# A change to a kernel

A Trainium2 kernel in raw Bass. Each change is traced through the code before it is run; then its result is given, and at the end why.

## The inputs

From the reference program:

~~~python
kernel_name = 'mk_decoder_postln_d1_seqx_r4_9c9e71'
~~~

The reference program's inputs, by name, type and shape:

~~~text
x: float32 [4, 512, 1024]
ctx_4096: float32 [4, 1601, 1024]
L0_attn_w_down: float32 [128, 1024]
L0_attn_b_down: float32 [128]
L0_attn_w_up: float32 [1024, 128]
L0_attn_b_up: float32 [1024]
L0_attn_gate1: float32 []
L0_attn_hy_in_w: float32 [552, 128]
L0_attn_hy_conv_w: float32 [288, 1, 7]
L0_attn_hy_conv_b: float32 [288]
L0_attn_hy_dt_bias: float32 [4]
L0_attn_hy_A_log: float32 [4]
L0_attn_hy_D: float32 [4]
L0_attn_hy_fcD_w: float32 [4, 256]
L0_attn_hy_norm_w: float32 [256]
L0_attn_hy_out_w: float32 [128, 256]
L0_xattn_Wq_d: float32 [1024, 128]
L0_xattn_W_qk: float32 [128, 1024]
L0_xattn_Wkv_d: float32 [1024, 64]
L0_xattn_Wv_u: float32 [64, 1024]
L0_ffn_gate_w: int32 [1024, 3584]
L0_ffn_gate_z: int32 [8, 3584]
L0_ffn_gate_s: float32 [8, 3584]
L0_ffn_up_w: int32 [1024, 3584]
L0_ffn_up_z: int32 [8, 3584]
L0_ffn_up_s: float32 [8, 3584]
L0_ffn_down_w: int32 [3584, 1024]
L0_ffn_down_z: int32 [28, 1024]
L0_ffn_down_s: float32 [28, 1024]
~~~

## The kernel

This version passes the check below. Parts that the changes do not touch are left out, as marked.

~~~python
import concourse.bass as bass
from concourse import mybir
from contextlib import ExitStack
F32 = mybir.dt.float32
F32R = mybir.dt.float32r
I32 = mybir.dt.int32
ALU = mybir.AluOpType
ACT = mybir.ActivationFunctionType
AX = mybir.AxisListType.X
P = 128
L, NB = 4, 512
TOK = L * NB
HID = 1024
KC = HID // P
QT = NB // P
# ... lines 16 to 19 left out
RING = 4
INTER = 3584
NKV = 1601
LAT = 64
# ... lines 24 to 57 left out
def mixer(nc, d, ctxT, wkv_in, wqd_in, wqk_in, wv_in, kvd, cq, ident, shared, x1):
    with ExitStack() as ctx:
        def sb(name, shape, dt=F32):
            return ctx.enter_context(nc.sbuf_tensor(name, shape, dt))
        def sem(name):
            return ctx.enter_context(nc.semaphore("a_" + name))
        T, V, S, G, Q = nc.tensor, nc.vector, nc.scalar, nc.gpsimd, nc.sync
        small, small_late = sem("small"), sem("small_late")
        xin = [sem(f"xin{k}") for k in range(L + 1)]
        xres, stored = [sem(f"xres{k}") for k in range(RING)], [sem(f"out{k}") for k in range(RING)]
# ... lines 68 to 143 left out
        def sync():
# ... lines 145 to 192 left out
            for r in range(RING):
                Q.wait_ge(stored[r], NT // RING * 16)
# ... lines 195 to 197 left out
        def tensor():
# ... lines 199 to 248 left out
            def turn(i, n):
                b = OUTS[n]
                for z in range(2):
# ... lines 252 to 257 left out
                    elif z:
# ... lines 259 to 266 left out
            def project_out(i, n):
# ... lines 268 to 270 left out
                elif n == 0:
# ... lines 272 to 360 left out
        def scalar():
# ... lines 362 to 468 left out
            def normalise(t):
                r = t % RING
                if t >= RING:
                    S.wait_ge(stored[r], 16 * (t // RING))
# ... lines 473 to 475 left out
                S.dma_start(x1[t * P:(t + 1) * P, :], xo[:, r, :]).then_inc(stored[r], 16)
# ... lines 477 to 502 left out
        def vector():
# ... lines 504 to 536 left out
            for i in range(2):
# ... lines 538 to 627 left out
                for k in range(QT):
                    weights(k)
                    mix(k, {2: (0, 1), 3: (2,)}.get(k, ()))
# ... lines 631 to 645 left out
                V.wait_ge(s_bup, t + 1)
                V.wait_ge(s_up, t + 1)
                for k in range(2):
                    sl = slice(k * 512, (k + 1) * 512)
                    V.scalar_tensor_tensor(out=xr[:, r, sl], in0=xr[:, r, sl], scalar=2.0, in1=ps[2 * (t % 2) + k][:, :],
                                           op0=ALU.mult, op1=ALU.add).then_inc(s_res, 1)
                for k in range(2):
                    V.wait_ge(s_res, 2 * t + k + 1)
                    own(V.bn_stats(stats[:, r, k, :], xr[:, r, k * 512:(k + 1) * 512]))
                V.wait_ge(s_own, n)
                if t >= RING:
                    V.wait_ge(s_out, t - RING + 1)
                own(V.bn_aggr(mv[:, r, :], stats[:, r, :, :].rearrange("p a b -> p (a b)")))
                V.wait_ge(s_own, n)
                V.tensor_scalar(rstd[:, r:r + 1], mv[:, r, 1:2], 1e-5, None, ALU.add).then_inc(s_var, 1)
            def normalise(t):
                r = t % RING
                V.wait_ge(s_std, t + 1)
                own(V.reciprocal(rstd[:, r:r + 1], rstd[:, r:r + 1]))
                V.wait_ge(s_own, n)
                V.tensor_scalar(nmr[:, r:r + 1], mv[:, r, 0:1], rstd[:, r:r + 1], -1.0,
                                ALU.mult, ALU.mult).then_inc(s_nmr, 1)
            for t in range(NT):
                project(t)
                if t:
                    normalise(t - 1)
            normalise(NT - 1)
        def gpsimd():
            G.wait_ge(s_prep, 7)
            def first_weights():
                G.wait_ge(s_mix, 1)
                G.memset(keys["kv"][:, NKV:KPAD], 0.0).then_inc(s_pad, 1)
                G.wait_ge(s_wts, 64)
            for t in range(NT):
                if t == KEYS_AT:
                    first_weights()
                G.wait_ge(xres[t % RING], 16 * (t // RING + 1))
                G.tensor_tensor(xr[:, t % RING, :], xr[:, t % RING, :], bup[:, :], ALU.add).then_inc(s_bup, 1)
        sync()
        tensor()
        scalar()
        vector()
        gpsimd()
        nc.all_engine_barrier()
AXY = mybir.AxisListType.XY
NHEAD = L * HEADS
UNITS = QT
NU = NHEAD * UNITS
PAIRS = 2 * NHEAD
BY_POOL = [(0, 0), (1, 1), (2, 2), (3, 3), (0, 1)]
BY_SCALAR = [(3, 2), (2, 3)]
BY_DMA = [(0, 2), (1, 3), (2, 0), (3, 1), (1, 2), (3, 0), (0, 3), (1, 0), (2, 1)]
SCORE = [[(0, 402, 110), (402, 400, 512)], [(798, 402, 110), (1200, 402, 512)]]
SIDE = [(110, 912, 0, 802), (114, 913, 802, NKV)]
CN_AT = {28: (1, 0), 36: (1, 1), 76: (2, 0), 84: (2, 1), 140: (3, 0), 148: (3, 1)}
KEYS_LOAD = {24: (2, 0), 25: (2, 1), 52: (3, 0), 53: (3, 1)}
# ... lines 702 to 710 stand in the diff
LATENT_AT = 9
OUT_AT = 11
MOVES = 3
# ... lines 714 to 720 stand in the diff
        if k % 8 == 5 and k + 3 < NU:
            out.append(("project", (k + 3) // 4, 0))
        if k % 4 == OUT_AT % 4 and k >= OUT_AT:
            out.append(("output", (k - OUT_AT) // 4, 0))
        if k in CN_AT:
            out.append(("cn", *CN_AT[k]))
        if 1 <= k <= NU:
            out.append(("turn", k - 1, 0))
    return out
def special(k):
    return k in CN_AT or k % 8 == 5 and k + 3 < NU or k % 4 == OUT_AT % 4 and k >= OUT_AT
def attention(nc, d, kvd, cq, ident, shared, raw, wint, x1, x2):
    with ExitStack() as ctx:
        def sb(name, shape, dt=F32):
            return ctx.enter_context(nc.sbuf_tensor(name, shape, dt))
        def sem(name):
            return ctx.enter_context(nc.semaphore("b_" + name))
        T, V, S, G, Q = nc.tensor, nc.vector, nc.scalar, nc.gpsimd, nc.sync
        kin = [sem(f"kin{b}") for b in range(L)]
        yin, stored = [sem("yin0"), sem("yin1")], [sem("stored0"), sem("stored1")]
        s_zero, s_kh0, s_kl0, s_kh, s_kl = (sem(n) for n in ("zero", "kh0", "kl0", "kh", "kl"))
        s_cnp, s_cn = sem("cn_ps"), sem("cn")
        s_q, s_qh, s_ql, s_qf = sem("q"), sem("qh"), sem("ql"), sem("q_kept")
        s_sc, s_nm, s_ex, s_tt = (sem(n) for n in ("scores", "nm", "ex", "turned"))
        s_part = sem("nm_part")
        s_move, s_block, s_cross = [sem("move0"), sem("move1")], sem("block"), sem("cross")
        s_tr, s_pe = sem("tr"), sem("pe")
        s_pv, s_ot, s_sm, s_rd, s_op, s_yo, s_ya = (sem(n) for n in ("pv", "ot", "sm", "rd", "out_ps", "yo", "ya"))
        s_own, s_var, s_std, s_nmr, s_norm, s_norm_act = (sem(n) for n in ("vector_own", "var", "std", "nmr", "norm", "norm_act"))
        s_root = sem("root")
        s_rin, s_sub, s_cast = [sem(f"raw{j}") for j in range(RAW)], sem("sub"), sem("cast")
        s_wout = [sem(f"wint{j}") for j in range(RAW)]
        keys = keys_of(shared)
        wqk, wv, cn, kv = (keys[n] for n in ("wqk", "wv", "cn", "kv"))
        keys_end = KPAD + 2 * HEADS * LAT + L * NKT * LAT
        y0 = sb("b_y0", [P, QT, HID])
        rw = [sb(f"b_rw{j}", [P, HID], I32) for j in range(RAW - 1)]
        rz = [sb(f"b_rz{j}", [P, HID], I32) for j in range(RAW - 1)]
        raw_at = keys_end + NB
        rw.insert(0, shared[:, raw_at:raw_at + HID].bitcast(I32))
        rz.insert(0, shared[:, raw_at + HID:raw_at + 2 * HID].bitcast(I32))
        y = [y0, sb("b_y1", [P, QT, HID])]
        kh = [sb(f"b_kh{j}", [P, KPAD], F32R) for j in range(2)]
        kl = [sb(f"b_kl{j}", [P, KPAD], F32R) for j in range(2)]
        qs = [sb(f"b_qs{j}", [P, 2, NB], F32R) for j in range(2)]
        pr = [sb(f"b_pr{j}", [P, KPAD]) for j in range(2)]
        tn = [sb(f"b_tn{j}", [P, 4, 2, SEG]) for j in range(2)]
        pt = [sb(f"b_pt{j}", [P, 4, 2, SEG]) for j in range(2)]
        pt.append(shared[:, NXC + 2 * NSZ - 8 * SEG:NXC + 2 * NSZ].rearrange("p (a z e) -> p a z e", a=4, z=2))
        pe = [sb(f"b_pe{j}", [P, NKT - NDT, 2, P]) for j in range(3)]
        qf = shared[:, keys_end:keys_end + NB]
        ot = sb("b_ot", [P, NB])
        yo = sb("b_yo", [P, 2, QT, LAT])
        nm = sb("b_nm", [P, 2])
        nm0 = sb("b_nm_first", [P, 2])
        den = sb("b_den", [P, 2, QT, 2])
# ... lines 777 to 789 left out
        AT = {ev: n for n, ev in enumerate(EVENTS)}
# ... lines 791 to 796 left out
        def bank_free(eng, ev):
            if AT[ev]:
# ... lines 799 to 801 left out
                elif kind == "turn":
                    eng.wait_ge(s_pe, g + 1)
                elif kind == "cn":
                    eng.wait_ge(s_cn, 2 * (g - 1) + e + 1)
                else:
                    eng.wait_ge(s_yo, g + 1)
        def sync():
# ... lines 809 to 816 left out
            def load(i):
                n, j = BLOCKS[i]
                if i >= RAW:
                    Q.wait_ge(s_wout[i % RAW], 16 * (i // RAW))
                Q.dma_start(rw[i % RAW][:, :], raw[n + "w"][j, :, :]).then_inc(s_rin[i % RAW], 16)
                if i >= RAW:
                    Q.wait_ge(s_sub, i - RAW + 1)
                Q.dma_start(rz[i % RAW][:, :], raw[n + "z"][j:j + 1, :].broadcast_to([P, HID])).then_inc(s_rin[i % RAW], 16)
            def store(i):
                n, j = BLOCKS[i]
                Q.wait_ge(s_cast, i + 1)
                Q.dma_start(wint[n][j, :, :], rw[i % RAW][:, :].bitcast(F32)).then_inc(s_wout[i % RAW], 16)
            def store_rows(b, q):
                if b < L - 1:
                    Q.wait_ge(s_norm, QT * b + q + 1)
                elif q % 2:
# ... lines 833 to 835 left out
                Q.dma_start(x2_v[b, :, q, :], y[b % 2][:, q, :]).then_inc(stored[b % 2], 16)
            def load_rows(b, q):
                if b >= 2:
                    Q.wait_ge(stored[b % 2], 16 * QT * (b // 2))
                Q.dma_start(y[b % 2][:, q, :], x1_v[b, :, q, :]).then_inc(yin[b % 2], 16)
# ... lines 841 to 845 left out
            for i in range(RAW):
                load(i)
            for b in range(2):
                for q in range(QT):
                    load_rows(b, q)
            def pair(p):
                exchange(p)
                i = block_of(p - 2) if p >= 2 else None
                if i is not None and i + RAW < len(BLOCKS):
                    load(i + RAW)
# ... lines 856 to 862 left out
                b, n = p // (PAIRS // L) - 1, p % (PAIRS // L) - STORE_PAIR
                if b >= 0 and 0 <= n < QT:
                    store_rows(b, n)
                if b >= 0 and b + 2 < L and QT <= n < 2 * QT:
                    load_rows(b + 2, n - QT)
            def late(early):
                for p in range(LATE, PAIRS):
# ... lines 870 to 877 left out
        def tensor():
# ... lines 879 to 888 left out
            def project(g):
# ... lines 890 to 892 left out
                T.matmul(mi[:, :], wqk[:, h:h + 2, :].rearrange("p a e -> p (a e)"), cq[:, b * NB:(b + 1) * NB],
                         start=True, stop=True).then_inc(s_q, 1)
            def scores(u, half):
# ... lines 896 to 904 left out
                if half and u:
                    T.wait_ge(s_ex, 2 * u - 1)
                elif u >= 2:
                    T.wait_ge(s_ex, 2 * u - 2)
                for k0, n, col in SCORE[half]:
                    at = half_at(u, half) + col
                    for z, k in enumerate((kh, kl)):
# ... lines 912 to 933 left out
            def turn(u):
                ev = ("turn", u, 0)
                bank_free(T, ev)
                T.wait_ge(s_ex, 2 * u + 2)
# ... lines 938 to 940 left out
            def output(g):
# ... lines 942 to 948 left out
                ins.then_inc(s_op, 1)
            project(0)
            scores(0, 0)
            for k in range(NU + OUT_AT):
# ... lines 953 to 960 left out
                if k >= WEIGH_AT and (k - WEIGH_AT) // 2 < PAIRS:
# ... lines 962 to 968 left out
        def scalar():
            for half, (lo, hi, k0, k1) in enumerate(SIDE):
                S.copy(kh[0][:, k0:k1], kv[:, k0:k1]).then_inc(s_kh0, 1)
            def project(g):
                S.wait_ge(s_q, g // 2 + 1)
# ... lines 974 to 979 left out
            def exponent(u, half):
# ... lines 981 to 990 left out
                S.activation(pr[u % 2][:, k0:k1], sc[:, at + lo:at + hi], ACT.Exp, bias=nm[:, u % 2:u % 2 + 1],
                             accum_out=den[:, g % 2, q, half:half + 1]).then_inc(s_ex, 1)
# ... lines 993 to 1004 left out
            def out_latent(g):
                S.wait_ge(s_pv, 2 * g + 2)
                if g:
                    S.wait_ge(s_op, g)
# ... lines 1009 to 1013 left out
            for k in range(NU + OUT_AT):
# ... lines 1015 to 1026 left out
                if k % 2 and 3 <= k < 2 * PAIRS + 3:
                    cross((k - 3) // 2)
            def last_rows():
# ... lines 1030 to 1032 left out
            return lambda: std(L - 1), last_rows
        def vector():
# ... lines 1035 to 1058 left out
            def maximum(u):
# ... lines 1060 to 1062 left out
                if u >= 2:
                    V.wait_ge(s_ex, 2 * u - 2)
# ... lines 1065 to 1068 left out
            def turn(u):
                V.wait_ge(s_ex, 2 * u + 2)
# ... lines 1071 to 1073 left out
            def output(g):
                V.wait_ge(s_sm, g + 1)
                V.reciprocal(rd[:, g % 2, :], rd[:, g % 2, :]).then_inc(s_rd, 1)
                V.wait_ge(s_op, g + 1)
# ... lines 1078 to 1080 left out
                V.tensor_tensor(yo[:, g % 2, :, :], mi[:, 0:QT * LAT].rearrange("p (q e) -> p q e", q=QT),
                                rd[:, g % 2, :].unsqueeze(2).broadcast_to([P, QT, LAT]), ALU.mult).then_inc(s_yo, 1)
            def statistics(b, q, c):
                nonlocal own
                if q == 0 and c == 0:
                    V.wait_ge(s_ya, HEADS * (b + 1))
                V.bn_stats(stats[:, q, c, :], y[b % 2][:, q, c * 512:(c + 1) * 512]).then_inc(s_own, 1)
                own += 1
            def variance(b):
                nonlocal own
                V.wait_ge(s_own, own)
                for q in range(QT):
                    ins = V.bn_aggr(mv[:, q, :], stats[:, q, :, :].rearrange("p a b -> p (a b)"))
                ins.then_inc(s_own, 1)
                own += 1
                V.wait_ge(s_own, own)
                if b < L - 1:
                    V.tensor_scalar(var[:, :], mv[:, :, 1], 1e-5, None, ALU.add).then_inc(s_own, 1)
                    own += 1
                else:
                    V.tensor_scalar(rstd[:, :], mv[:, :, 1], 1e-5, None, ALU.add).then_inc(s_var, 1)
            def root_bits():
                nonlocal own
                V.wait_ge(s_own, own)
                V.tensor_single_scalar(rstd[:, :].bitcast(I32), var[:, :].bitcast(I32), 1, ALU.logical_shift_right).then_inc(s_own, 1)
                own += 1
            def root_start():
                V.wait_ge(s_own, own)
                V.tensor_scalar(rstd[:, :].bitcast(I32), rstd[:, :].bitcast(I32), -1.0, float(0x5f3759df),
                                ALU.mult, ALU.add).then_inc(s_var, 1)
            def factors(b):
                nonlocal own
                V.wait_ge(s_std, 1)
                V.reciprocal(rstd[:, :], rstd[:, :]).then_inc(s_own, 1)
                own += 1
                V.wait_ge(s_own, own)
                V.scalar_tensor_tensor(out=nmr[:, :], in0=mv[:, :, 0], scalar=-1.0, in1=rstd[:, :],
                                       op0=ALU.mult, op1=ALU.mult).then_inc(s_nmr, 1)
            def norm_piece(k):
                b, n = k // 64 - 1, k % 64
                if b < 0:
                    return
                if n in LN_SLOTS:
                    statistics(b, *divmod(LN_SLOTS.index(n), 2))
                elif n == LN_VAR:
                    variance(b)
                elif n == LN_VAR + 1:
                    root_bits()
                elif n == LN_VAR + 2:
                    root_start()
            low_keys(0)
            project_first()
            low_keys(1)
            for t in pr:
                ins = V.memset(t[:, NKV:KPAD], 0.0)
            ins.then_inc(s_zero, 1)
            first_maximum(0)
            for k in range(NU + OUT_AT):
                if k < NU:
                    maximum(k)
                if k % 4 == OUT_AT % 4 and k >= OUT_AT:
                    output((k - OUT_AT) // 4)
                if k in CN_AT:
                    keep_latent(*CN_AT[k])
                if 1 <= k <= NU:
                    turn(k - 1)
                if k + 1 < NU:
# ... lines 1148 to 1164 stand in the diff
                    G.wait_ge(s_sc, 2 * UNITS * HEADS * (b - 1))
                G.wait_ge(kin[b], 32)
                G.tensor_copy(kh[b % 2][:, 0:NKV], kv[:, 0:NKV]).then_inc(s_kh, 1)
                G.wait_ge(s_kh, b)
                G.tensor_tensor(kl[b % 2][:, 0:NKV], kv[:, 0:NKV], kh[b % 2][:, 0:NKV].bitcast(F32), ALU.subtract).then_inc(s_kl, 1)
            def blocks(p):
                s = p % 2
                G.wait_ge(s_tt, 2 * p + 2)
                if p >= MOVES:
                    G.wait_ge(s_pv, p - MOVES + 1)
                for n, (a, c) in enumerate(BY_POOL):
                    G.tensor_copy(pt[p % MOVES][32 * c:32 * c + 32, a, :, :], tn[s][32 * a:32 * a + 32, c, :, :]).then_inc(s_block, 1)
                    G.wait_ge(s_block, len(BY_POOL) * p + n + 1)
            def split_queries(g):
                q = qs[g // 2 % 2]
                G.wait_ge(s_qf, g // 2)
                for z, (high, low) in enumerate(((slice(0, LAT), slice(LAT, P)), (slice(LAT, P), slice(0, LAT)))):
                    G.tensor_copy(q[high, z, :], qf[high, :]).then_inc(s_qh, 1)
                    G.wait_ge(s_qh, g + z + 1)
                    G.tensor_tensor(q[low, z, :], qf[high, :], q[high, z, :].bitcast(F32), ALU.subtract).then_inc(s_ql, 1)
                    G.wait_ge(s_ql, g + z + 1)
            def sums(g):
                G.wait_ge(s_ex, (g + 1) * UNITS * 2)
                if g >= 2:
                    G.wait_ge(s_yo, g - 1)
                G.tensor_tensor(rd[:, g % 2, :], den[:, g % 2, :, 0], den[:, g % 2, :, 1], ALU.add).then_inc(s_sm, 1)
            def output(g):
                b, h = g // HEADS, g % HEADS
                if h == 0:
                    G.wait_ge(yin[b % 2], 16 * QT * (b // 2 + 1))
                G.wait_ge(s_yo, g + 1)
                yh = y[b % 2][:, :, h * LAT:(h + 1) * LAT]
                G.tensor_tensor(yh, yh, yo[:, g % 2, :, :], ALU.add).then_inc(s_ya, 1)
            def normalise(b, q):
                G.wait_ge(s_nmr, b + 1)
                G.tensor_scalar(y[b % 2][:, q, :], y[b % 2][:, q, :], rstd[:, q:q + 1], nmr[:, q:q + 1],
                                ALU.mult, ALU.add).then_inc(s_norm, 1)
            def root_step(b, n):
                G.wait_ge(s_var, b + 1)
                done = (4 * ROOT_STEPS + 1) * b + 4 * n
                G.wait_ge(s_root, done)
                G.tensor_tensor(step[:, :], rstd[:, :], rstd[:, :], ALU.mult).then_inc(s_root, 1)
                G.wait_ge(s_root, done + 1)
                G.tensor_tensor(step[:, :], step[:, :], var[:, :], ALU.mult).then_inc(s_root, 1)
                G.wait_ge(s_root, done + 2)
                G.tensor_scalar(step[:, :], step[:, :], -0.5, 1.5, ALU.mult, ALU.add).then_inc(s_root, 1)
                G.wait_ge(s_root, done + 3)
                G.tensor_tensor(rstd[:, :], rstd[:, :], step[:, :], ALU.mult).then_inc(s_root, 1)
            def factors(b):
                G.wait_ge(s_root, (4 * ROOT_STEPS + 1) * (b + 1) - 1)
                G.tensor_tensor(step[:, :], mv[:, :, 0], rstd[:, :], ALU.mult).then_inc(s_root, 1)
                G.wait_ge(s_root, (4 * ROOT_STEPS + 1) * (b + 1))
                G.tensor_scalar(nmr[:, :], step[:, :], -1.0, None, ALU.mult).then_inc(s_nmr, 1)
            def prepare(i):
                G.wait_ge(s_rin[i % RAW], 32 * (i // RAW + 1))
                G.tensor_tensor(rw[i % RAW][:, :], rw[i % RAW][:, :], rz[i % RAW][:, :], ALU.subtract).then_inc(s_sub, 1)
                G.wait_ge(s_sub, i + 1)
                G.tensor_copy(rw[i % RAW][:, :].bitcast(F32R), rw[i % RAW][:, :]).then_inc(s_cast, 1)
            G.wait_ge(s_zero, 2)
            split_keys(1)
            for p in range(PAIRS + 4):
                if p < PAIRS:
                    blocks(p)
                if p % 2 and p < PAIRS:
                    sums(p // 2)
                if p % 2 and p >= 5:
                    output((p - 5) // 2)
                if p < PAIRS and block_of(p) is not None:
                    prepare(block_of(p))
                b, n = p // (PAIRS // L), p % (PAIRS // L)
                if 1 <= b < L and ROOT_PAIR <= n < ROOT_PAIR + ROOT_STEPS:
                    root_step(b - 1, n - ROOT_PAIR)
                if 1 <= b < L and n == LN_PAIR:
                    factors(b - 1)
                if 1 <= b < L and LN_PAIR <= n < LN_PAIR + QT:
                    normalise(b - 1, n - LN_PAIR)
                if n == 2 and 1 <= b <= 2:
                    split_keys(b + 1)
                if p % 4 == 1 and 2 * p + 6 < NU:
                    split_queries((p + 3) // 2)
# ... lines 1245 to 1255 stand in the diff
NB2 = HALF // 512
XR = 8
# ... lines 1258 to 1263 stand in the diff
    (0, 3, 1, 0, 3, 1, 0, 2, 1, 0, 1, 2, 0, 2, 0, 0, 2, 0, 0, 2, 0, 0, 2, 0))]
NT2 = 2 * NI
PERIODS = NT2 + 3
KEPT = 4
LOW_AT = [2 + 2 * k for k in range(KC)]
ADDED = [f"{n}{k}" for n in "ug" for k in range(1, KEPT)]
EVICTED = [f"{n}{k}" for n in "ug" for k in range(KEPT)]
EXTRA = {}
for when, what in (list(zip(((0, 0), (0, 0), (0, 3), (0, 6), (0, 9), (0, 14), (0, 17), (0, 20)), (("x", 0, k) for k in range(KC))))
                   + list(zip(((NI - 1, 20), (NI - 1, 22), (NI - 1, 23), (NI, 0), (NI, 3), (NI, 6), (NI, 9), (NI, 12)),
                              (("x", 1, k) for k in range(KC))))
# ... lines 1275 to 1282 stand in the diff
    EXTRA.setdefault((p, 8), []).append(("b", 0, n))
    EXTRA.setdefault((p, 16), []).append(("stat", 0, n))
for h, p in enumerate(LN_AT):
    for when, what in (((p, 4), "var"), ((p, 12), "sqrt"), ((p + 1, 0), "factors")):
        EXTRA.setdefault(when, []).append((what, 0, h))
    for c, when in enumerate(((p + 1, 6), (p + 1, 12), (p + 1, 18), (p + 2, 0))):
        EXTRA.setdefault(when, []).append(("norm", 0, OR * h + c))
def walk():
    for p in range(PERIODS):
        for n, (x, lag) in enumerate(STEPS):
            for e in EXTRA.get((p, n), ()):
                yield p, e
            yield p, (x, p - lag)
def in_bank(e):
    return e[0] in ("x", "r", "b") or len(e) == 2 and 0 <= e[1] < NT2
def ffn(nc, d, wint, x2, y_out, rest, b):
    with ExitStack() as ctx:
        def sb(name, shape, dt=F32):
            return ctx.enter_context(nc.sbuf_tensor(name, shape, dt))
        def sem(name):
            return ctx.enter_context(nc.semaphore("c_" + name))
        T, V, S, G, Q = nc.tensor, nc.vector, nc.scalar, nc.gpsimd, nc.sync
        s_ident, s_scales = sem("ident"), sem("scales")
        xin, stored = sem("xin"), [sem(f"out{k}") for k in range(OR)]
        s_kept, s_stage = [sem(f"kept{k}") for k in range(2)], [sem(f"stage{k}") for k in range(2)]
        s_w = {n: [sem(f"w_{n}{k}") for k in range(2)] for n in "gud"}
        s_p = {n: sem("p_" + n) for n in "gud"}
        s_a = {n: sem("a_" + n) for n in "gud"}
        s_e, s_add, s_silu, s_h, s_hh, s_hl = (sem(n) for n in ("evicted", "added", "silu", "h", "hh", "hl"))
        s_turn, s_xh, s_xl, s_init = (sem(n) for n in ("turn", "xh", "xl", "acc_init"))
        s_own, s_var, s_std, s_nmr, s_out = (sem(n) for n in ("vector_own", "var", "std", "nmr", "normalised"))
        ident = sb("c_ident", [P, P])
        sgu = sb("c_sgu", [P, 2 * KC, NI])
        part = {n: [sb(f"c_sum_{n}{j}", [P, HALF]) for j in range(2)] for n in "gu"}
        scaled = [sb(f"c_scaled{j}", [P, HALF]) for j in range(2)]
        sg = sb("c_sg", [P, HALF])
        h = sb("c_h", [P, HALF])
        stats = sb("c_stats", [P, OR, 2, 6])
        mv = sb("c_mv", [P, OR, 2])
        rstd = sb("c_rstd", [P, OR])
        d1 = sb("c_dw_int1", [P, HID], F32R)
        w = {"g": [sb("c_gw_int0", [P, HID], F32R)], "u": [sb("c_uw_int0", [P, HID], F32R)]}
# ... lines 1325 to 1330 stand in the diff
        xh = sb("c_xh", [P, KC, HALF], F32R)
        xl = sb("c_xl", [P, KC, HALF], F32R)
        acc = sb("c_acc", [P, KC, HALF])
        sd = sb("c_sd", [P, KC, NI])
        nmr = sb("c_nmr", [P, OR])
        pair = [ctx.enter_context(nc.psum_tensor(f"c_ps{k}", [P, HALF], F32)) for k in range(4)]
        x2_v = x2.rearrange("(f t p) n -> f t p n", f=2, p=P)
        accd = nc.dram_tensor("accd", [P, KC, HALF], F32).ap()
        out_v = y_out.rearrange("(f t p) n -> f t p n", f=2, p=P)
        SEQ = [e for p, e in walk() if in_bank(e)]
        SLOT = {e: n for n, e in enumerate(SEQ)}
        def consumed(eng, e):
            if e[0] == "x":
                eng.wait_ge(s_xl, e[1] * KC + e[2] + 1)
            elif e[0] == "r":
                eng.wait_ge(s_init, KC + e[2] + 1)
            elif e[0] == "b":
                eng.wait_ge(s_init, 2 * KC + e[2] + 1)
            elif e[0] in EVICTED:
                eng.wait_ge(s_e, e[1] * len(EVICTED) + EVICTED.index(e[0]) + 1)
            elif e[0][0] == "d":
                eng.wait_ge(s_a["d"], e[1] * KC + int(e[0][1]) + 1)
            else:
                eng.wait_ge(s_a[e[0][0]], e[1] * (KC - KEPT) + int(e[0][1]) - KEPT + 1)
        def scale(x, t):
            n, k, j = x[0], int(x[1]), t % NI
            return sd[:, k, j:j + 1] if n == "d" else sgu[:, "gu".index(n) * KC + k, j:j + 1]
        def sync():
            def load(n, t):
                if t < NT2:
                    if t >= 2:
                        Q.wait_ge(s_p[n], (t - 1) * KC)
                    Q.dma_start(w[n][t % 2][:, :].bitcast(F32), wint[n][t % NI, :, :]).then_inc(s_w[n][t % 2], 16)
            def load_rows(f, t):
                if f:
                    Q.wait_ge(s_turn, KC)
                    for k in range(2):
                        Q.wait_ge(b['stored'][k], 16 * QT * 2)
                Q.dma_start(xs[:, t, :], x2_v[f, t]).then_inc(xin, 16)
            def keep(q):
                Q.wait_ge(s_a["d"], (NI - 1) * KC + 2 * q + 2)
                Q.dma_start(accd[:, 2 * q:2 * q + 2, :], acc[:, 2 * q:2 * q + 2, :]).then_inc(s_kept[q // 2], 16)
            def stage(n):
                if n == 0:
                    for q in range(2):
                        Q.wait_ge(s_kept[q], 32)
                    Q.wait_ge(s_turn, 3 * KC)
                if n >= 2:
                    Q.wait_ge(s_turn, 3 * KC + n - 1)
                Q.dma_start(xs[:, n % 2, :].rearrange("p (c k) -> p c k", c=KC),
                            accd[:, :, n * P:(n + 1) * P]).then_inc(s_stage[n % 2], 16)
            def store(f, t):
                Q.wait_ge(s_out, f * HT + t + 1)
                Q.dma_start(out_v[f, t], xs[:, t % OR + (0 if f else OR), :]).then_inc(stored[t % OR], 16)
            def early(p):
                n = p - LATE
# ... lines 1387 to 1401 stand in the diff
            rest["late"](early)
            Q.wait_ge(b['op'], NHEAD)
            Q.dma_start(sd[:, :, :], d["sd"]).then_inc(s_scales, 16)
            for n, t in SECOND:
                load(n, t)
            for p in range(NT2):
                if p >= 3:
                    load("d", p - 1)
                if p == NI + 2:
                    keep(3)
                if p >= 1:
                    load("g", p + 1)
                if p == NI + 1:
                    for q in range(3):
                        keep(q)
                load("u", p + 2)
                if p == 0:
                    rest["last_stores"]()
                if 3 <= p < 3 + HT:
                    load_rows(1, p - 3)
                for h in range(2):
                    if p == LN_AT[h] + 2:
                        for c in range(OR):
                            store(0, OR * h + c)
                if p + 2 in BACK_AT:
                    stage(BACK_AT.index(p + 2))
            load("d", NT2 - 1)
            for t in range(HT):
                store(1, t)
            for r in range(OR):
                Q.wait_ge(stored[r], 16 * 4)
        def tensor():
            T.wait_ge(s_ident, 16)
            def product(x, t):
                n, k = x[0], int(x[1])
                slot = SLOT[x, t]
                if k == 0:
                    T.wait_ge(s_w[n][t % 2], 16 * (t // 2 + 1))
                    if n == "d":
                        T.wait_ge(s_hh, t + 1)
                        T.wait_ge(s_hl, t + 1)
                if n == "u" and t % NI == 0:
                    T.wait_ge(s_xl, t // NI * KC + k + 1)
                consumed(T, SEQ[slot - 4]) if slot >= 4 else None
                for z, v in enumerate((hh[t % 2][:, :], hl[t % 2][:, :]) if n == "d" else (xh[:, k, :], xl[:, k, :])):
                    for b in range(NB2):
                        ins = T.matmul(pair[slot % 4][:, b * 512:(b + 1) * 512], w[n][t % 2][:, k * P:(k + 1) * P],
                                       v[:, b * 512:(b + 1) * 512], start=(z == 0), stop=(z == 1))
                ins.then_inc(s_p[n], 1)
            def turn(e):
                kind, f, k = e
                slot = SLOT[e]
                if slot >= 4:
                    consumed(T, SEQ[slot - 4])
                if kind == "x" and k == 0:
                    T.wait_ge(xin, 16 * HT * (f + 1))
                for t in range(HT):
# ... lines 1459 to 1468 left out
            T.wait_ge(b['ex'], 2 * NU)
            for n, e in enumerate(SEQ):
                if n == 3:
                    T.wait_ge(b['yo'], NHEAD)
                if e[0] == "b":
                    back(e)
                elif len(e) == 3:
# ... lines 1476 to 1479 left out
            for t in range(HT):
                r = t % OR
                if t >= OR:
                    T.wait_ge(s_out, HT + t - OR + 1)
# ... lines 1484 to 1486 left out
        def scalar():
            def evict(x, t):
# ... lines 1489 to 1495 left out
                else:
                    m = t * len(ADDED) + ADDED.index(x)
# ... lines 1498 to 1507 left out
            def high(t):
                if t == 0:
                    S.wait_ge(b['stored'][1], 16 * QT * 2)
# ... lines 1511 to 1521 left out
            def keep_back(n, ps):
                if n >= OR:
                    S.wait_ge(stored[n % OR], 16)
# ... lines 1525 to 1534 left out
            for p, e in walk():
                if e[0] == "x":
                    keep_turned(e[1], e[2], pair[SLOT[e] % 4])
                elif e[0] == "r":
                    start_sum(e[2], pair[SLOT[e] % 4])
                elif e[0] == "b":
                    keep_back(e[2], pair[SLOT[e] % 4])
                elif e[0] == "norm":
                    normalise(e[2])
                elif e == ("tail", 0, 1):
                    rest["last_std"]()
                elif e == ("tail", 0, 3):
                    rest["last_rows_act"]()
                elif e[0] == "sqrt":
                    root(e[2])
                elif len(e) == 2:
# ... lines 1551 to 1556 left out
            for t in range(HT + 1):
                if t < HT:
                    S.wait_ge(s_var, 2 + t + 1)
                    S.activation(rstd[:, t % OR:t % OR + 1], rstd[:, t % OR:t % OR + 1], ACT.Sqrt).then_inc(s_std, 1)
                if t:
                    r = (t - 1) % OR
                    if t > OR:
                        S.wait_ge(stored[r], 16 * 3)
                    S.wait_ge(s_nmr, 2 + t)
                    S.activation(xs[:, r, :], pair[r][:, :], ACT.Identity, bias=nmr[:, r:r + 1],
                                 scale=rstd[:, r:r + 1]).then_inc(s_out, 1)
        def vector():
            own = 0
            def accumulate(x, t):
                n, k = x[0], int(x[1])
                if t == 0 and k == KEPT:
                    V.wait_ge(s_scales, 32)
                total = before = acc[:, k, :] if n == "d" else part[n][t % 2][:, :]
                if n == "d":
                    if t == 0:
                        V.wait_ge(s_xh, k + 1)
                        before = xh[:, k, :].bitcast(F32)
                    elif t == NI:
                        V.wait_ge(s_init, KC + k + 1)
                    elif t == LOW_AT[k] + 1:
                        V.wait_ge(s_init, k + 1)
                    else:
                        V.wait_ge(s_a[n], (t - 1) * KC + k + 1)
                elif k == KEPT:
                    V.wait_ge(s_add, t * len(ADDED) + ADDED.index(f"{n}{k - 1}") + 1)
                else:
                    V.wait_ge(s_a[n], t * (KC - KEPT) + k - KEPT)
                V.wait_ge(s_p[n], t * KC + k + 1)
                V.scalar_tensor_tensor(out=total, in0=pair[SLOT[x, t] % 4][:, :], scalar=scale(x, t), in1=before,
                                       op0=ALU.mult, op1=ALU.add).then_inc(s_a[n], 1)
            def low_turned(f, k, ps):
                V.wait_ge(s_xh, f * KC + k + 1)
                V.tensor_tensor(xl[:, k, :], ps[:, :], xh[:, k, :].bitcast(F32), ALU.subtract).then_inc(s_xl, 1)
            def statistics(n):
                nonlocal own
                V.wait_ge(s_init, 2 * KC + n + 1)
                for c in range(2):
                    ins = V.bn_stats(stats[:, n % OR, c, :], xs[:, OR + n % OR, c * 512:(c + 1) * 512])
                ins.then_inc(s_own, 1)
                own += 1
            def variance():
                nonlocal own
                V.wait_ge(s_own, own)
                for r in range(OR):
                    ins = V.bn_aggr(mv[:, r, :], stats[:, r, :, :].rearrange("p a b -> p (a b)"))
                ins.then_inc(s_own, 1)
                own += 1
                V.wait_ge(s_own, own)
                V.tensor_scalar(rstd[:, :], mv[:, :, 1], 1e-5, None, ALU.add).then_inc(s_var, 1)
            def factors(h):
                nonlocal own
                V.wait_ge(s_std, h + 1)
                V.reciprocal(rstd[:, :], rstd[:, :]).then_inc(s_own, 1)
                own += 1
                V.wait_ge(s_own, own)
                V.scalar_tensor_tensor(out=nmr[:, :], in0=mv[:, :, 0], scalar=-1.0, in1=rstd[:, :],
                                       op0=ALU.mult, op1=ALU.mult).then_inc(s_nmr, 1)
            for p, e in walk():
                if e[0] == "x":
# ... lines 1621 to 1628 stand in the diff
                    if e[2]:
                        V.wait_ge(s_out, OR)
                    variance()
                elif e[0] == "factors":
                    factors(e[2])
                elif in_bank(e) and len(e) == 2 and e[0] not in EVICTED:
                    accumulate(*e)
            V.wait_ge(s_a["d"], NT2 * KC)
            V.wait_ge(s_out, HT)
            for t in range(HT + 1):
                r = t % OR
                if t < HT:
                    if t >= OR:
                        V.wait_ge(s_out, HT + t - OR + 1)
                    V.wait_ge(s_turn, 4 * KC + t + 1)
                    for c in range(2):
                        ins = V.bn_stats(stats[:, r, c, :], pair[r][:, c * 512:(c + 1) * 512])
                    ins.then_inc(s_own, 1)
                    own += 1
                    V.wait_ge(s_own, own)
                    V.bn_aggr(mv[:, r, :], stats[:, r, :, :].rearrange("p a b -> p (a b)")).then_inc(s_own, 1)
                    own += 1
                    V.wait_ge(s_own, own)
                    V.tensor_scalar(rstd[:, r:r + 1], mv[:, r, 1:2], 1e-5, None, ALU.add).then_inc(s_var, 1)
                if t:
                    r = (t - 1) % OR
                    V.wait_ge(s_std, 2 + t)
                    V.reciprocal(rstd[:, r:r + 1], rstd[:, r:r + 1]).then_inc(s_own, 1)
                    own += 1
                    V.wait_ge(s_own, own)
                    V.scalar_tensor_tensor(out=nmr[:, r:r + 1], in0=mv[:, r, 0:1], scalar=-1.0, in1=rstd[:, r:r + 1],
                                           op0=ALU.mult, op1=ALU.mult).then_inc(s_nmr, 1)
        def gpsimd():
            def add(x, t):
                n, k = x[0], int(x[1])
                m = t * len(ADDED) + ADDED.index(x)
                total = part[n][t % 2][:, :]
                if k > 1:
                    G.wait_ge(s_add, m)
                G.wait_ge(s_e, t * len(EVICTED) + EVICTED.index(x) + 1)
                G.tensor_tensor(total, total, scaled[m % 2][:, :], ALU.add).then_inc(s_add, 1)
            def hidden(t):
                if t:
                    G.wait_ge(s_hl, t)
                    G.wait_ge(s_hh, t)
                G.wait_ge(s_silu, t + 1)
                G.wait_ge(s_a["u"], (t + 1) * (KC - KEPT))
                G.tensor_tensor(h[:, :], sg[:, :], part["u"][t % 2][:, :], ALU.mult).then_inc(s_h, 1)
            def low(t):
                if t == 0:
                    G.wait_ge(b['stored'][1], 16 * QT * 2)
                if t >= 2:
                    G.wait_ge(s_p["d"], (t - 1) * KC)
                G.wait_ge(s_hh, t + 1)
                G.tensor_tensor(hl[t % 2][:, :], h[:, :], hh[t % 2][:, :].bitcast(F32), ALU.subtract).then_inc(s_hl, 1)
            def add_low(k):
                G.wait_ge(s_a["d"], LOW_AT[k] * KC + k + 1)
# ... lines 1686 to 1703 left out
def network(nc, d, out):
    x1 = nc.dram_tensor("x1", [TOK, HID], F32).ap()
    x2 = nc.dram_tensor("x2", [TOK, HID], F32).ap()
    kvd = nc.dram_tensor("kvd", [L, LAT, NKV], F32).ap()
    wint = {n: nc.dram_tensor("wint_" + n, [INTER // P, P, HID], F32).ap() for n in "gud"}
    raw = {n + z: d["c_" + n + z] for n in "gud" for z in "wz"}
    with nc.sbuf_tensor("cq", [P, TOK], F32) as cq, nc.sbuf_tensor("ident", [P, P], F32) as ident, \
            nc.sbuf_tensor("shared", [P, NXC + 2 * NSZ], F32) as shared:
        mixer(nc, {k[2:]: v for k, v in d.items() if k[:2] == "a_"}, d["b_ctxT"], d["b_wkv"], d["b_wqd"],
              d["b_wqk"], d["b_wv"], kvd, cq, ident, shared, x1)
        rest, sems = attention(nc, {k[2:]: v for k, v in d.items() if k[:2] == "b_"}, kvd, cq, ident, shared, raw, wint, x1, x2)
    ffn(nc, {k[2:]: v for k, v in d.items() if k[:2] == "c_"}, wint, x2, out, rest, sems)
# ... lines 1716 to 1762 left out
~~~

## The check

Each version is built for the chip and then run in the instruction-level simulator with its race detector on. The run must end, and the outputs must be finite and agree with the reference within bounds. A version can fail by a data race, a semaphore race, a deadlock, NaN or inf, wrong values, a read of memory that it has not written, or a refusal by the build. The simulator fills memory that was never written with NaN and refuses most reads of bytes that still belong to an earlier tile. The race detector takes semaphore waits and drains, with what follows from them, as order. Queue order serves between TensorE's matmuls and transposes, except in the row-tile case below; on another engine it does not order a compute instruction's write after an earlier compute instruction's read, whatever the distance. It also counts as data races, when nothing orders them, two engines on one PSUM bank and 32-partition quadrant, reads included; two matmuls from different row tiles of one tiling mode into one bank and quadrant; and two Pool instructions in which different Q7 cores both read or both write the same 16 partitions, the cores being counted from each operand's start partition. A wait on an engine's compute instruction covers its earlier compute instructions. Most reads of SBUF or PSUM bytes last written under another tensor's name are refused, padding included.

## Change 1, to the kernel above

~~~diff
--- before.py
+++ after.py
@@ -702,9 +702,9 @@
 NBLK = INTER // P
 BLOCKS = [(n, j) for j in range(NBLK) for n in "gud"]
 PER_BATCH = len(BLOCKS) // L
-FREE = (1, 2, 5, 9, 13, 17, 21, 23, 25, 29, 31)
+FREE = [(1, 2, 5, 9, 13, 17, 21, 23, 25, 29, 31)] * (L - 1) + [(1, 2, 5, 9, 13, 17, 21, 23, 25, 30, 31)]
 LATE = 3 * (PAIRS // L)
-BUSY = [n for n in range(PAIRS // L) if n not in FREE]
+BUSY = [[n for n in range(PAIRS // L) if n not in free] for free in FREE]
 LN_SLOTS = [15, 16, 19, 20, 23, 24, 27, 28]
 LN_VAR, ROOT_PAIR, ROOT_STEPS, LN_PAIR, STORE_PAIR = 31, 17, 3, 20, 23
 WEIGH_AT = 6
@@ -714,7 +714,7 @@
 RAW = 3
 def block_of(p):
     b, n = p // (PAIRS // L), p % (PAIRS // L)
-    return b * PER_BATCH + BUSY.index(n) if n in BUSY else None
+    return b * PER_BATCH + BUSY[b].index(n) if n in BUSY[b] else None
 def ring_events():
     out = [("project", 0, 0)]
     for k in range(NU + OUT_AT):
@@ -1148,17 +1148,17 @@
                     first_maximum(k + 1)
                 if k < NU:
                     norm_piece(k)
-            def last_statistics():
-                for q in range(QT):
-                    for c in range(2):
-                        statistics(L - 1, q, c)
+            def last_statistics(q):
+                for c in range(2):
+                    statistics(L - 1, q, c)
+            def last_variance():
                 variance(L - 1)
             def last_rows():
                 factors(L - 1)
                 V.wait_ge(s_nmr, L)
                 for k in (0, 2):
                     V.tensor_scalar(y[1][:, k, :], y[1][:, k, :], rstd[:, k:k + 1], nmr[:, k:k + 1], ALU.mult, ALU.add).then_inc(s_norm, 1)
-            return last_statistics, last_rows
+            return last_statistics, last_variance, last_rows
         def gpsimd():
             def split_keys(b):
                 if b >= 2:
@@ -1245,11 +1245,11 @@
         late, last_stores = sync()
         tensor()
         last_std, last_rows_act = scalar()
-        last_statistics, last_rows = vector()
+        last_statistics, last_variance, last_rows = vector()
         gpsimd()
         rest = dict(late=late, last_stores=last_stores, last_std=last_std, last_rows_act=last_rows_act,
-                    last_statistics=last_statistics, last_rows=last_rows)
-        return rest, dict(stored=stored, wout=s_wout, q=s_q, ex=s_ex, yo=s_yo, op=s_op)
+                    last_statistics=last_statistics, last_variance=last_variance, last_rows=last_rows)
+        return rest, dict(stored=stored, wout=s_wout, sub=s_sub, q=s_q, ex=s_ex, yo=s_yo, op=s_op)
 NI = INTER // P
 HALF = TOK // 2
 HT = HALF // P
@@ -1258,6 +1258,7 @@
 OR = 4
 FIRST = [("u", 0), ("g", 0)]
 FIRST_PAIR = 29
+ROWS_AT = {28: (0,), 29: (1, 2), 30: (3, 4, 6), 31: (7, 5)}
 SECOND = [("u", 1), ("g", 1), ("d", 0), ("d", 1)]
 STEPS = [(x, lag) for x, lag in zip(
     "u0 d6 g4 u1 d7 g5 u2 d0 g6 u3 g7 d1 g0 d2 u4 g1 d3 u5 g2 d4 u6 g3 d5 u7".split(),
@@ -1275,8 +1276,10 @@
                    + list(zip(((NI + 2, 3), (NI + 2, 6), (NI + 2, 9), (NI + 2, 12), (NI + 2, 14), (NI + 2, 17), (NI + 2, 20), (NI + 2, 22)),
                               (("r", 0, k) for k in range(KC))))):
     EXTRA.setdefault(when, []).append(what)
-for n, when in enumerate(((0, 22), (1, 0), (1, 3), (1, 5))):
+for n, when in enumerate(((0, 16), (0, 22), (1, 0), (1, 3))):
     EXTRA.setdefault(when, []).append(("tail", 0, n))
+for q, when in enumerate(((0, 1), (0, 1), (0, 4), (0, 10))):
+    EXTRA.setdefault(when, []).append(("last", 0, q))
 BACK_AT = [NI + 5 + 2 * n + 3 * (n // OR) for n in range(HT)]
 LN_AT = [BACK_AT[OR * h + OR - 1] + 1 for h in range(2)]
 for n, p in enumerate(BACK_AT):
@@ -1325,6 +1328,7 @@
         for n in "gu":
             w[n].append(sb(f"c_{n}w_int1", [P, HID], F32R))
         w["d"] = [sb("c_dw_int0", [P, HID], F32R), d1]
+        sb("c_pad", [P, 4])
         xs = sb("c_xs", [P, XR, HID])
         hh = [sb(f"c_hh{j}", [P, HALF], F32R) for j in range(2)]
         hl = [sb(f"c_hl{j}", [P, HALF], F32R) for j in range(2)]
@@ -1387,15 +1391,15 @@
                 if FIRST_PAIR <= n < FIRST_PAIR + len(FIRST):
                     Q.wait_ge(b['wout'][0], 16 * len(BLOCKS) // RAW)
                     load(*FIRST[n - FIRST_PAIR])
-                if n >= PAIRS // L - QT:
-                    Q.wait_ge(b['stored'][0], 16 * QT * 2)
-                    Q.wait_ge(b['stored'][1], 16 * QT)
-                    load_rows(0, n - (PAIRS // L - QT))
-                if p == PAIRS - 1:
-                    for k in range(RAW):
-                        Q.wait_ge(b['wout'][k], 16 * len(BLOCKS) // RAW)
-                    for t in range(QT, HT):
-                        load_rows(0, t)
+                for t in ROWS_AT.get(n, ()):
+                    if t < QT:
+                        Q.wait_ge(b['stored'][0], 16 * QT * 2)
+                    elif t < QT + 2:
+                        Q.wait_ge(b['wout'][t - QT + 1], 16 * len(BLOCKS) // RAW)
+                    else:
+                        Q.wait_ge(b['sub'], len(BLOCKS) - HT + t + 1)
+                    load_rows(0, t)
+                if p == PAIRS - 3:
                     Q.wait_ge(b['q'], NHEAD // 2)
                     Q.dma_start(ident[:, :], d["ident"]).then_inc(s_ident, 16)
                     Q.dma_start(sgu[:, :, :], d["gus"]).then_inc(s_scales, 16)
@@ -1621,8 +1625,10 @@
                     low_turned(e[1], e[2], pair[SLOT[e] % 4])
                 elif e[0] == "stat":
                     statistics(e[2])
+                elif e[0] == "last":
+                    rest["last_statistics"](e[2])
                 elif e == ("tail", 0, 0):
-                    rest["last_statistics"]()
+                    rest["last_variance"]()
                 elif e == ("tail", 0, 2):
                     rest["last_rows"]()
                 elif e[0] == "var":
~~~

### Trace

1. The diff, hunk by hunk.
- `FREE`/`BUSY` become one list per batch. In the last batch pair 29 is busy and pair 30 is free.
- `block_of` indexes `BUSY[b]`.
- `last_statistics` takes one row `q`. `last_variance` is split off.
- `rest` carries `last_variance`, and the semaphore dict carries `sub`.
- `ROWS_AT` schedules the xs loads: 28:(0), 29:(1,2), 30:(3,4,6), 31:(7,5).
- "tail" events move earlier, and four "last" events are added.
- `sb("c_pad", [P, 4])` goes in front of `xs`, so `xs, hh, hl, xh, xl, acc, sd, nmr` all move up.
- `early` gets new waits per row. The ident and scale loads move to pair 125.
- Vector's walk calls the new functions.

2. Block schedule. INTER//P = 28, so there are 84 blocks, 21 per batch. HEADS = 16, NHEAD = 64, PAIRS = 128 and there are 32 pairs per batch. The last list holds 32 - 11 = 21 entries and ends 27, 28, 29. Blocks 81, 82 and 83 are thus prepared at pairs 123, 124 and 125. Block 83 is loaded by `load(i + RAW)` with i = 80 (pair 122), at pair 124. Pool's `prepare(83)` at 125 waits for 32 * 28 on `s_rin[2]`, which that load supplies. No cycle appears. The line that issues `store` is left out.

3. Event handling. `("last", 0, q)` has length 3 and its kind is not x, r or b, so `in_bank` is false and `SLOT` is unchanged. The printed Scalar and Tensor loops skip it. Pool's loop is left out.

4. Does `last_statistics(0)` at (0, 1) hang? It waits for `s_ya` >= 64. Pool raises that in attention's `output(63)` at p = 131, after Vector's own `output(63)`, which precedes ffn in Vector's stream. It closes. Rows 1 to 3 follow in queue order, and `variance` waits for `s_own` at the final count. `variance` at (0, 16) comes after (0, 10), as it must.

5. Removed wait `b['stored'][1], 16 * QT`: rows 4 to 7 of x2 are batch 1. The same SP queue executed `load_rows(3, q)`, whose `if b >= 2` wait demands `stored[1]` >= 64. That closes the DRAM read. Rows 0 to 3 still wait for `stored[0]` >= 128.

6. Moved ident and sgu loads: they land in bytes 0 to 2304, under `cq` (8192 bytes). `s_q` >= 32 means every projection matmul has finished. The last one is g = 62 at k = 245, so the wait is met near pair 125.

7. Index matching of the new waits. The attention order is y0 (16384), rw[1], rw[2], rz[1], rz[2] (4096 each), y1 (16384). The xs slots are 4096 bytes, so slots 0 to 3 are meant for y0, 4 and 5 for rw[1] and rw[2], 6 and 7 for rz[1] and rz[2]. Row 4 waits for `wout[1]` >= 448 (block 82) and row 5 for `wout[2]` >= 448 (block 83). Row 6 waits for `sub` >= 83 and row 7 for `sub` >= 84. These are right only if `xs` starts exactly where y0 starts.

8. Where was `xs` before the pad? NXC and NSZ are left out, so the absolute start of y0 is not printed. The relative position still follows from the version that passes.
- xs + hh + hl = 32768 + 8192 + 8192 = 49152, and y0 + rw + rz + y1 = 49152.
- In that version slot 7 is loaded at pair 127 with no wait for batch 3's y1. Batch 3 is still live there: `last_rows` comes later. So xs cannot end above the start of y1, giving xs <= y0.
- `xh` is filled from event (0, 0) on. The batch 3 statistics read y1 at (0, 22), and Scalar's own `last_rows_act` comes after that in its stream. A wait for y1's store ahead of the first `xh` write would therefore hang. So xh cannot start below the end of y1, giving xs >= y0.
Both together give xs = y0 exactly before the change.

9. Cross-check in bytes, before: ident 512, sgu 1792, part 16384, scaled 8192, sg and h 8192, stats 192, mv 32, rstd 16, then six weight tiles 24576. The sum is 59888, or 59904 if rstd's 16 bytes are rounded to 32. With 59904, y0 = 8192 + 512 + 51200, a `shared` of 12800 columns, which is plausible. The rounding rule is not printed. With tight packing the pad would give 59904, but then the old `xh` would have covered y1's last 16 bytes, which step 8 excludes.

10. Space after the pad: unrounded, 59904 + 32768 + 16384 + 3 * 32768 + 896 + 16 = 208272 bytes. Even with 32-byte rounding this stays under about 212,800, so no refusal for space.

11. Effect of the pad. `xs` now starts at least 16 bytes above y0.
- Slot 3 ends at least 16 bytes inside rw[1]. Row 3 is issued at pair 126 with only the `stored[0]` wait, ahead of row 4's `wout[1]` wait. Does anything order it after `store(82)`, which reads rw[1]? That store exists only after the cast at pair 124. The printed SP waits on `wout[1]` before this point come from `load(82)` and cover only block 79's store. None of these waits closes it.
- Slot 4 ends inside rw[2]. Row 4 waits for `wout[1]`, while `store(83)` is tracked by `wout[2]`, waited for only at row 5. No wait closes it either.
- Slot 7 ends inside y1 row 0, at least in columns 0 to 3, which `last_statistics(0)` reads later. That would be bytes written under the name `c_xs`.
- Slots 5 and 6 spill into rz[1] and rz[2]. Row 7 (`sub` >= 84) precedes row 5, but row 6's own wait is only for `sub` >= 83, which by itself does not cover Pool's subtraction 83 on rz[2], where slot 6's tail lies.

12. The Trainium skill's page "DMA: Bandwidth & Descriptors" says that two DMAs on one queue are not ordered and that only the full completion count is.

13. Weighing. The schedule, counts and events close. The pad is the deciding line, on a position inferred rather than printed. If the inference holds, the row 3 write against store 82's read is met first, at pair 126. The y1 read of foreign bytes comes later. If instead the pad is what brings exact alignment, every new wait matches and the version would pass. The forecast is a data race.

Verdict before the run: it fails with a data race (chance of passing: 42 in 100).

### Result

The version read memory that it had not written, or went out of bounds.

~~~text
RuntimeError: Attempt to read data for sbuf tensor b_y1 (id: 57) accessed memory that's potentially conflicting with
  - c_xs (line 1304, 
~~~

## Trying a fix

Step 11 found this: slot 7 of `xs` spills into y1 row 0. The message's refused read is of `b_y1` (id 57), overlapping `c_xs` (its line 1304; the rest is cut). The `c_pad` line shifts `xs` off y0, so removing it realigns every slot with its wait.

~~~diff
--- before.py
+++ after.py
@@ -1329,5 +1329,4 @@
             w[n].append(sb(f"c_{n}w_int1", [P, HID], F32R))
         w["d"] = [sb("c_dw_int0", [P, HID], F32R), d1]
-        sb("c_pad", [P, 4])
         xs = sb("c_xs", [P, XR, HID])
         hh = [sb(f"c_hh{j}", [P, HALF], F32R) for j in range(2)]
~~~

Without the pad, `xs` starts at y0 again, as step 8 derives from the passing version. Slots 0 to 3 then match `stored[0]`, 4 and 5 match `wout`, and 6 and 7 match `sub` at 83 and 84. No slot reaches y1, and space only shrinks. The earlier loads and tail events stay. The remaining risk is a fault of that schedule in left-out lines, such as where `store` is issued relative to `early`; it looks small. Chance of passing: 88 in 100.

The patched version passed the check.

The run confirms that removing `c_pad` clears the refused read and that the other hunks pass together; no run tested any of them alone, and the patched version was not run on a chip. The patch cures the fault, adds no order and gives up only the pad. That `xs` starts at y0 stays inferred, since the sizes before y0 are left out. No other printed place shows the same slip.

## Why change 1 failed

The case turns on a rule of the check: most reads of bytes last written under another tensor's name are refused, and this one was. Row 7's wait, `Q.wait_ge(b['sub'], len(BLOCKS) - HT + t + 1)`, guards `rz[2]` and does not cover the later reads of y1, where the final batch still lies. Before the change, the exact fit protected y1: the eight slots end where it begins. On a chip, x2 values would replace live elements of y1 whenever the load lands first, because nothing printed holds that load until y1 is finished (not run).

The trace in hindsight. Step 13 went wrong; step 11 had already found the reported fault. Step 13 ranked the row 3 write against `store(82)` first because its load is issued at pair 126. It assumed that the detector would report that pair, and the run, which went on to the refused read, shows that it did not. By the printed code, the row 7 load goes out at pair 127, while `last_statistics` waits for `s_ya` >= 64, reached only in Pool's trip 131. The refused read was thus very likely, and the run reported it.

Step 13 also kept the possibility that the pad brings exact alignment, although step 8 had derived exact alignment without it. The 42 percent was too high for that reason.

Step 11 is right that row 7's wait for `sub` >= 84 precedes row 5, so slot 5's spill into `rz[1]` is covered. The suspicions about rows 3, 4 and 6 were not borne out: their loads go out at pair 126, ahead of row 7's at pair 127, and the run reported no race on them. The patched version has none of those spills: each slot there coincides with the buffer that its wait guards.

To carry over. When a new tile is allocated ahead of buffers that reuse an earlier phase's bytes, recompute which old tile each slot ends in, and compare it with the wait that guards that slot's first write. Even the spill from a tile of four floats per partition into a live tile is enough to fail.
